# A change to a kernel

A Trainium2 kernel in raw Bass. Each change is traced through the code before it is run; then its result is given, and at the end why.

## The inputs

From the reference program:

~~~python
kernel_name = 'mk_xattn_seq_d2_seqx_r8_d16588'
_drawn_inputs = setup_inputs
def setup_inputs(seed: int=0):
    np.random.seed(seed)
    _w = jnp.asarray
    def _rec_inputs():
        import jax
        import jax.numpy as jnp
        _rk = jax.random.key(seed)
        x = -0.0002928 + 1 * jax.random.normal(jax.random.fold_in(_rk, 1), (8, 100, 128), jnp.float32)
        _lenS = 100 - jax.random.randint(jax.random.fold_in(_rk, 7), (8,), 0, max(1, 100 // 4) + 1, jnp.int32)
        _lenS2 = 1444 - jax.random.randint(jax.random.fold_in(_rk, 8), (8,), 0, max(1, 1444 // 4) + 1, jnp.int32)
        _ctx_1024P = jax.random.normal(jax.random.fold_in(_rk, 11), (8, 16, 128), jnp.float32)
        _ctx_1024c = jax.random.dirichlet(jax.random.fold_in(_rk, 511), 0.3 * jnp.ones((16,), jnp.float32), (8, 1444))
        _ctx_1024t = jnp.einsum('bsk,bkd->bsd', _ctx_1024c, _ctx_1024P)
        _ctx_1024t = _ctx_1024t * jax.lax.rsqrt(jnp.mean(jnp.square(_ctx_1024t)) + 1e-12) * 0.953939
        ctx_1024 = -1.39393e-06 + 0.999914 * (_ctx_1024t + 0.3 * jax.random.normal(jax.random.fold_in(_rk, 611), (8, 1444, 128), jnp.float32))
        return (x, ctx_1024)
    x, ctx_1024 = _rec_inputs()
    def _L0_xattn_setup():
        import jax, jax.numpy as jnp
        import numpy as np
        B, Q, KV = (2, 256, 256)
        D_MODEL = 128
        N_HEADS = 16
        D_KV = 64
        EPS = 1e-06
        key = jax.random.key(seed)
        ks = jax.random.split(key, 7)
        s = 0.02
        return {'hidden_states': jax.random.normal(ks[0], (B, Q, D_MODEL), jnp.float32), 'key_value_states': jax.random.normal(ks[1], (B, KV, D_MODEL), jnp.float32), 'wq': jax.random.normal(ks[2], (D_MODEL, N_HEADS * D_KV), jnp.float32) * s, 'wk': jax.random.normal(ks[3], (D_MODEL, N_HEADS * D_KV), jnp.float32) * s, 'wv': jax.random.normal(ks[4], (D_MODEL, N_HEADS * D_KV), jnp.float32) * s, 'wo': jax.random.normal(ks[5], (N_HEADS * D_KV, D_MODEL), jnp.float32) * s, 'norm_w': jnp.ones((D_MODEL,), jnp.float32)}
    _L0_xattn_all = _L0_xattn_setup()
    _L0_xattn_in = {k: v for k, v in _L0_xattn_all.items() if k in ('wq', 'wk', 'wv', 'wo', 'norm_w')}
    del _L0_xattn_all
    def _L1_xattn_setup():
        import jax, jax.numpy as jnp
        import numpy as np
        B, SR, SF, D = (8, 256, 256, 128)
        key = jax.random.key(seed)
        k1, k2 = jax.random.split(key)
        H_real = jax.random.normal(k1, (B, SR, D), dtype=jnp.float32)
        H_fake = jax.random.normal(k2, (B, SF, D), dtype=jnp.float32)
        return {'H_real': H_real, 'H_fake': H_fake}
    _L1_xattn_all = _L1_xattn_setup()
    _L1_xattn_in = {k: v for k, v in _L1_xattn_all.items() if k in ()}
    del _L1_xattn_all
    return {'x': x, 'ctx_1024': ctx_1024, 'L0_xattn_wq': _L0_xattn_in['wq'], 'L0_xattn_wk': _L0_xattn_in['wk'], 'L0_xattn_wv': _L0_xattn_in['wv'], 'L0_xattn_wo': _L0_xattn_in['wo'], 'L0_xattn_norm_w': _L0_xattn_in['norm_w']}
def setup_inputs(seed=0):
    import zlib
    import numpy as np
    out = dict(_drawn_inputs(seed))
    spreads = {'L0_xattn_norm_w': (1.0, 0.6)}
    factors = {'L0_xattn_wq': 2.854, 'L0_xattn_wk': 2.956}
    for name, (base, spread) in spreads.items():
        noise = np.random.default_rng([zlib.crc32(name.encode()), seed]).standard_normal(out[name].shape)
        drawn = base * np.exp(spread * noise) if base else spread * noise
        out[name] = jnp.asarray(drawn.astype(out[name].dtype))
    for name, factor in factors.items():
        out[name] = (out[name] * factor).astype(out[name].dtype)
    return out
~~~

## The kernel

This version passes the check below. Parts that the changes do not touch are left out, as marked.

~~~python
from contextlib import ExitStack
import concourse.bass as bass
from concourse import mybir
F32 = mybir.dt.float32
F32R = mybir.dt.float32r
ALU = mybir.AluOpType
ACT = mybir.ActivationFunctionType
AX = mybir.AxisListType
EPS = 1e-6
DH = 64
P = 128
QD = 32
def bass_two_cross_attentions(nc, x, ctx_in, wq, wk, wv, wo, norm_w, out):
    B, Q, D = x.shape
    S = ctx_in.shape[1]
    H = wq.shape[1] // DH
    HP = H // 2
# ... lines 18 to 27 stand in the diff
    NG = STEPS // 2
    ODD = ITEMS.index(LATE) // 2
    CHUNKS = [(0, 512), (512, 512), (1024, S - 1024)]
    NC = len(CHUNKS)
    TURN_SLOTS = [(0, 4), (4, 4), (8, 3)]
    DMA_LAG, HI_LAG, LO_LAG, PV_LAG = 3, 4, 5, 7
    TOTAL = STEPS * B + 2 * ODD + PV_LAG + 2
    LAST_LATE = STEPS * B + ITEMS.index(LATE)
    def item_at(step):
        b, s = divmod(step, STEPS)
        if step < 0 or b > B:
            return None
        item = ITEMS[s]
        return item if (1 <= b if item == LATE else b < B) else None
    def rows(item):
        return Q if item == LATE else min(P, R - P * item)
    def quadrants(item):
        return 2 if rows(item) <= 2 * QD else 4
    UPTO = []
    for step in range(STEPS * (B + 1)):
        UPTO.append((UPTO[-1] if UPTO else 0) + (item_at(step) is not None))
    def upto(step):
        return 0 if step < 0 else UPTO[min(step, len(UPTO) - 1)]
    GROUPS = [(b, g) for b in range(B + 1) for g in range(NG)
              if item_at(STEPS * b + 2 * g) is not None or item_at(STEPS * b + 2 * g + 1) is not None]
    def group_at(step, lag):
        b, s = divmod(step - lag, STEPS)
        return ((b, s // 2) if (b, s // 2) in GROUPS else None), s % 2
    def number(group):
        return GROUPS.index(group)
    def tiles(group, piece):
        b, g = group
        there = [t for t in range(2) if item_at(STEPS * b + 2 * g + t) is not None
                 and quadrants(item_at(STEPS * b + 2 * g + t)) > 2 * piece]
        return (there[0], len(there)) if there else None
    PIECES = [(group, piece) for group in GROUPS for piece in range(2) if tiles(group, piece)]
    def pieces_to(group, piece=1):
# ... lines 65 to 68 left out
    UNITS = []
    for b, g in GROUPS:
        if g != ODD:
            UNITS.append(("pair", b, g))
        else:
            if b >= 1:
                UNITS.append(("late", b - 1, g))
            if b < B:
                UNITS.append(("last", b, g))
    def unit_no(unit):
        return UNITS.index(unit) + 1
    def last_unit_no(group):
        b, g = group
        if g != ODD:
            return unit_no(("pair", b, g))
        return unit_no(("last", b, g)) if b < B else unit_no(("late", b - 1, g))
    def product_at(step):
        group, half = group_at(step, PV_LAG)
        if group is None:
            return None
        b, g = group
        if g != ODD:
            return ("pair", b, g), half, 2
        unit = ("late", b - 1, g) if half == 0 else ("last", b, g)
        return (unit, 0, 1) if unit in UNITS else None
    def finished_at(step):
        had = product_at(step - 1)
        return had[0] if had is not None and had[1] == had[2] - 1 else None
    OUT_HEADS = {(4, "B"): range(0, 4), (5, "B"): range(4, 8), (6, "B"): range(8, 12), (7, "A"): range(12, 16)}
    OUT_STEP = 7
    ROW_STEP = 8
    FIN_STEP = 4
    CTX_STEPS = [11, 12, 13]
    ODD_PAIRS = {(2, "A"): 0, (3, "A"): 1, (8, "B"): 2, (9, "A"): 3, (10, "A"): 4, (10, "B"): 5}
# ... lines 103 to 110 stand in the diff
        if b == 0:
            if place == "A" and s < HP - 1:
                yield "pair", 0, s + 1
        elif b % 2 == 1:
            if (s, place) in ODD_PAIRS and b + 1 < B:
                yield "pair", b + 1, ODD_PAIRS[s, place]
        elif (s, place) in EVEN_PAIRS and b < B:
            yield "pair", b, EVEN_PAIRS[s, place]
# ... lines 119 to 122 left out
        if (s, place) == (ROW_STEP, "A") and 1 <= b <= B:
            yield "rows", b - 1, 0
        if s in CTX_STEPS and place == "A" and b + 1 < B:
            yield "ctx", b + 1, CTX_STEPS.index(s)
    USES = [use for step in range(TOTAL) for place in "AB" for use in bank_uses(step, place)]
    def use_no(use):
        return USES.index(use) + 1
    HI_USES = [use for use in USES if use[0] in ("pair", "ctx")]
    def hi_no(use):
        return HI_USES.index(use) + 1
# ... lines 133 to 139 stand in the diff
        def sem(name):
            return stack.enter_context(nc.semaphore(name))
        ident = sb("ident", [P, P])
        lo_rows = sb("lo_rows", [P, 1])
        hi_rows = sb("hi_rows", [P, 1])
        norm_col = sb("norm_col", [P, 1])
        x_T = sb("x_T", [P, B * Q])
        xn_T = sb("xn_T", [P, B * Q])
        wqk = sb("wqk", [P, H * D])
        wvo = sb("wvo", [P, H * D])
        q_hi = sb("q_hi", [P, 2, R], F32R)
        q_lo = sb("q_lo", [P, 2, R], F32R)
        ctx_raw = sb("ctx_raw", [P, SLOTS, D])
        c_hi = [sb(f"c_hi{i}", [P, SLOTS, D], F32R) for i in range(2)]
        c_lo = [sb(f"c_lo{i}", [P, FULL, D], F32R) for i in range(2)]
# ... lines 155 to 167 stand in the diff
        x1_lo = sb("x1_lo", [P, Q], F32R)
        x1_rows = sb("x1_rows", [P, D])
        late_T = sb("late_T", [P, Q])
        result = sb("result", [P, D])
        blocks = sb("blocks", [P, 2, 2, 4, SLOTS, QD])
        with ExitStack() as early:
# ... lines 174 to 177 left out
            x_sq = staged("x_sq", [P, B, D])
            wqT = staged("wqT", [P, HP * D])
            wkT = staged("wkT", [P, HP * D])
            x_rows = staged("x_rows", [P, B, D])
            xn_rows = staged("xn_rows", [P, B, D])
            stats = staged("stats", [P, 7, B])
            staged("gap", [P, H * D - 7 * B])
            wv_sb = staged("wv_sb", [P, H * DH])
            wo_sb = staged("wo_sb", [P, HP, D])
            wvT = staged("wvT", [P, HP * D])
        turned_p = sb("turned_p", [P, 5, 8, SLOTS, QD], F32R)
        LO_REGIONS = [0, 1, 3]
        HI_REGIONS = [2, 4]
        def lo_region(group):
            return LO_REGIONS[number(group) % 3]
# ... lines 193 to 197 left out
        ps_o = ps("ps_o", 1)
# ... lines 199 to 212 left out
        consts_ready = sem("consts_ready")
# ... lines 214 to 232 left out
        wvo_ready = sem("wvo_ready")
# ... lines 234 to 241 left out
        exped = sem("exped")
        tail_hi = sem("tail_hi")
        tail_split = sem("tail_split")
        block_turned = sem("block_turned")
        landed = [[sem(f"landed{piece}_{i}") for i in range(2)] for piece in range(2)]
        rounded = sem("rounded")
        remainder = sem("remainder")
        product = sem("product")
# ... lines 250 to 259 stand in the diff
        c_hi_done = sem("c_hi_done")
        c_lo_done = sem("c_lo_done")
        stack_steps = sem("stack_steps")
        tail_masked = sem("tail_masked")
        o_normed = sem("o_normed")
        x1_hi_done = sem("x1_hi_done")
        x1_split = sem("x1_split")
        stored = sem("stored")
        def need(eng, semaphore, value):
            if value > 0:
                eng.wait_ge(semaphore, value)
# ... lines 271 to 274 left out
        def cT_main(cT, c):
            j0, nj = TURN_SLOTS[c]
            return cT[:, 0:MAIN].rearrange("p (b j i) -> p j b i", b=4, i=QD)[:, j0:j0 + nj]
        def ps_main(bank, c):
            return bank[:, 0:P * TURN_SLOTS[c][1]].rearrange("p (j b i) -> p j b i", b=4, i=QD)
        def cT_tail(cT):
            return cT[:, MAIN:S]
        def ps_tail(bank):
            return bank[:, P * TURN_SLOTS[NC - 1][1]:P * TURN_SLOTS[NC - 1][1] + TAIL]
# ... lines 284 to 289 stand in the diff
            def load_ctx(b):
# ... lines 291 to 297 stand in the diff
                half = slice(512 * i, 512 * (i + 1))
                sp.dma_start(wq_sb[:, half], wq[:, half]).then_inc(wq_loaded[i], 16)
                sp.dma_start(wk_sb[:, half], wk[:, half]).then_inc(wk_loaded[i], 16)
                if i == 0:
                    sp.dma_start(norm_col[:, :], norm_w.rearrange("(d a) -> d a", a=1)).then_inc(norm_loaded, 16)
                    sp.wait_ge(consts_begun, 1)
                    load_ctx(0)
            sp.dma_start(wv_sb[:, :], wv).then_inc(wvo_loaded, 16)
            sp.dma_start(wo_sb[:, :, :], wo.rearrange("(g e) d -> e g d", e=P)).then_inc(wvo_loaded, 16)
            def spread(group):
                b, g = group
                n = number(group)
                sp.wait_ge(block_turned, 2 * upto(STEPS * b + 2 * g + 1))
                if n >= 3:
                    sp.wait_ge(product, last_unit_no(GROUPS[n - 3]))
                elif n == 2:
                    sp.wait_ge(wvo_ready, 4)
# ... lines 315 to 360 stand in the diff
                    else:
                        sp.wait_ge(ctx0_turned, NC)
                    sp.wait_ge(c_lo_done, 3 * (b + 1))
                    sp.wait_ge(stack_steps, 3 * (b + 1))
                    load_ctx(b + 1)
                if s == STORE_STEP and b >= 2:
                    sp.wait_ge(bank_read, use_no(("final", b - 2, 0)))
                    sp.dma_start(out[b - 2, :, :], result[0:Q, :]).then_inc(stored, 16)
            sp.wait_ge(bank_read, use_no(("final", B - 1, 0)))
            sp.dma_start(out[B - 1, :, :], result[0:Q, :]).then_inc(stored, 16)
            sp.wait_ge(stored, 16 * B)
        @block.gpsimd
        def _(pool):
            pool.memset(ident[:, :], 0.0).then_inc(ident_begun, 1)
            pool.wait_ge(ident_begun, 1)
            pool.affine_select(out=ident[:, :], in_=ident[:, :], compare_op=ALU.not_equal, fill=1.0,
                               base=0, pattern=[[-1, P]], channel_multiplier=1).then_inc(ident_ready, 1)
            pool.memset(ctx_raw[:, FULL, :], 0.0).then_inc(consts_begun, 1)
            pool.memset(lo_rows[:, :], 1.0).then_inc(consts_begun, 1)
            for i in range(2):
# ... lines 381 to 394 stand in the diff
                pool.tensor_copy(tail_a[:, :].bitcast(F32R), raw).then_inc(stack_steps, 1)
                pool.wait_ge(stack_steps, 3 * b + 1)
                pool.tensor_tensor(dst, raw, tail_a[:, :], ALU.subtract).then_inc(stack_steps, 1)
                pool.wait_ge(stack_steps, 3 * b + 2)
                pool.tensor_scalar(tail_a[:, :], tail_a[:, :], hi_rows[:, 0:1], None, ALU.mult)\
                    .then_inc(tail_masked, 1)
                pool.tensor_scalar(dst, dst.bitcast(F32), lo_rows[:, 0:1], None, ALU.mult)\
                    .then_inc(tail_masked, 1)
                pool.wait_ge(tail_masked, 2 * (b + 1))
                pool.tensor_tensor(dst, tail_a[:, :], dst.bitcast(F32), ALU.add)\
                    .then_inc(stack_steps, 1)
            pool.wait_ge(ctx_loaded, 16 * 4)
            stack_tail(0)
            def split_tail(step):
                item = item_at(step)
                if item is None:
# ... lines 411 to 422 stand in the diff
                    return
                t0, nt = tiles(group, piece)
                def part(region):
                    return turned_p[:, region].rearrange("p (t a) s j -> p t a (s j)", t=2)[
                        :, t0:t0 + nt, 2 * piece:2 * piece + 2, 0:FULL * QD]
# ... lines 428 to 436 stand in the diff
                        pool.wait_ge(product, unit_no(("late", b - 2, ODD)))
                    pool.wait_ge(ctx_loaded, 64 * (b + 1))
                    stack_tail(b)
                if s == ROW_STEP and 1 <= b < B:
                    pool.wait_ge(bank_read, use_no(("out", b - 1, 0)))
                    pool.tensor_copy(x1_hi[:, :], x1_T[:, :]).then_inc(x1_hi_done, 1)
                    pool.wait_ge(x1_hi_done, b)
                    pool.tensor_tensor(x1_lo[:, :], x1_T[:, :], x1_hi[:, :].bitcast(F32),
                                       ALU.subtract).then_inc(x1_split, 1)
        @block.scalar
        def _(act):
            def copy_wqT(half):
                act.wait_ge(wT_turned, 2 * half + 1)
                act.activation(wqT[:, 512 * half:512 * (half + 1)], WEIGHT_BANKS[0], ACT.Copy).then_inc(wqT_copied, 1)
            def copy_wkT(half):
                act.wait_ge(wT_turned, 2 * half + 2)
                act.activation(wkT[:, 512 * half:512 * (half + 1)], WEIGHT_BANKS[1], ACT.Copy).then_inc(wkT_copied, 1)
            def copy_wqk(k):
                i, bank = WQK_BANKS[k]
                act.wait_ge(wqk_made, k + 1)
                act.activation(wqk[:, 512 * i:512 * (i + 1)], bank, ACT.Copy,
# ... lines 458 to 472 left out
            for c in range(NC):
                act.wait_ge(ctx0_turned, c + 1)
                t = act.activation(cT_main(cT_hi[0], c), ps_main(CTX0_BANKS[c], c), ACT.Copy)
                if c == NC - 1:
                    t = act.activation(cT_tail(cT_hi[0]), ps_tail(CTX0_BANKS[c]), ACT.Copy)
                t.then_inc(ctx0_hi, 1)
            act.wait_ge(pair0_made, 1)
            act.activation(of_pair(q_hi, 0), in_bank(PAIR0_BANK), ACT.Copy).then_inc(pair0_hi, 1)
            for i in range(2):
                act.wait_ge(x_turned, i + 1)
                act.activation(x_T[:, 400 * i:400 * (i + 1)], (ps_o, ps_m)[i][:, 0, 0:400], ACT.Copy)\
                    .then_inc(xT_copied, 1)
            def round_bank(step, place):
                b, s = divmod(step, STEPS)
                for use in bank_uses(step, place):
                    what, bb, k = use
                    if what == "pair":
                        act.wait_ge(bank_made, use_no(use))
                        act.activation(of_pair(q_hi, k), in_bank(ps_m[:, 0]), ACT.Copy).then_inc(bank_hi, 1)
                    elif what == "ctx":
                        act.wait_ge(bank_made, use_no(use))
                        t = act.activation(cT_main(cT_hi[bb % 2], k), ps_main(ps_m[:, 0], k), ACT.Copy)
                        if k == NC - 1:
                            t = act.activation(cT_tail(cT_hi[bb % 2]), ps_tail(ps_m[:, 0]), ACT.Copy)
                        t.then_inc(bank_hi, 1)
            def exponential(step):
                item = item_at(step)
                if item is None:
                    return
# ... lines 502 to 510 stand in the diff
                n = number(group)
                t0, nt = tiles(group, piece)
                def part(region):
                    return turned_p[:, region].rearrange("p (t a) s j -> p t (a s j)", t=2)[
                        :, t0:t0 + nt, 2 * RUN * piece:2 * RUN * (piece + 1)]
                act.wait_ge(landed[piece][n % 2], landed_value(group, piece))
                if n >= 2:
                    act.wait_ge(product, last_unit_no(GROUPS[n - 2]))
                act.activation(part(hi_region(group)), part(lo_region(group)).bitcast(F32), ACT.Copy)\
                    .then_inc(rounded, 1)
# ... lines 521 to 534 stand in the diff
                if s == OUT_STEP and b == B:
                    act.wait_ge(bank_read, use_no(("out", B - 1, 0)))
                    act.activation(x1_hi[:, :], x1_T[:, :], ACT.Copy).then_inc(x1_hi_done, 1)
                round_bank(step, "A")
                exponential(step)
                round_bank(step, "B")
# ... lines 541 to 546 stand in the diff
                if s in SPLIT_STEPS and 1 <= b < B:
                    if s == SPLIT_STEPS[0]:
                        act.wait_ge(ctx_loaded, 64 * (b + 1))
                        if b >= 2:
                            act.wait_ge(product, unit_no(("late", b - 2, ODD)))
                    round_ctx(b, SPLIT_STEPS.index(s))
                if step in WVT_STEPS:
                    i = WVT_STEPS[step]
                    act.wait_ge(wvT_turned, i + 1)
                    act.activation(wvT[:, 512 * i:512 * (i + 1)], ps_o[:, 0], ACT.Copy).then_inc(wvT_copied, 1)
                if step in WVO_STEPS:
                    i = WVO_STEPS[step]
                    act.wait_ge(wvo_made, i + 1)
                    act.activation(wvo[:, 512 * i:512 * (i + 1)], ps_o[:, 0], ACT.Copy).then_inc(wvo_ready, 1)
        @block.vector
        def _(dve):
# ... lines 563 to 568 left out
            dve.tensor_scalar(stats[0:Q, 1, :], stats[0:Q, 0, :], 1.0 / D, EPS, ALU.mult, ALU.add)\
                .then_inc(x_meansq, 1)
            dve.wait_ge(x_root, 1)
            dve.reciprocal(stats[0:Q, 3, :], stats[0:Q, 2, :]).then_inc(x_newton, 1)
# ... lines 573 to 598 left out
            def read_bank(step, place):
                for use in bank_uses(step, place):
                    what, bb, k = use
                    if what == "pair":
                        dve.wait_ge(bank_hi, hi_no(use))
                        lo_part(of_pair(q_lo, k), in_bank(ps_m[:, 0]), of_pair(q_hi, k)).then_inc(bank_read, 1)
                    elif what == "ctx":
                        dve.wait_ge(bank_hi, hi_no(use))
                        hi, lo = cT_hi[bb % 2], cT_lo[bb % 2]
                        t = lo_part(cT_main(lo, k), ps_main(ps_m[:, 0], k), cT_main(hi, k))
                        if k == NC - 1:
                            t = lo_part(cT_tail(lo), ps_tail(ps_m[:, 0]), cT_tail(hi))
                        t.then_inc(bank_read, 1)
                    elif what == "out":
                        dve.wait_ge(bank_made, use_no(use))
                        dve.wait_ge(xT_copied, 2)
                        dve.tensor_tensor(x1_T[:, :], ps_m[:, 0, 0:Q], x_T[:, bb * Q:(bb + 1) * Q],
                                          ALU.add).then_inc(bank_read, 1)
                        if bb == B - 1:
                            dve.wait_ge(x1_hi_done, B)
                            lo_part(x1_lo[:, :], x1_T[:, :], x1_hi[:, :]).then_inc(x1_split, 1)
                    elif what == "rows":
                        dve.wait_ge(bank_made, use_no(use))
                        dve.tensor_copy(x1_rows[0:Q, :], ps_m[0:Q, 0, 0:D]).then_inc(bank_read, 1)
                    elif what == "final":
                        dve.wait_ge(bank_made, use_no(use))
                        dve.wait_ge(late_inverted, bb + 1)
# ... lines 626 to 661 stand in the diff
                if item is None:
                    return
                m, s = rows(item), step % STEPS
                dve.wait_ge(scored, upto(step))
                dve.tensor_reduce(neg_max[0:m, s:s + 1], score_tile(step, m), AX.X, ALU.max,
                                  negate=True).then_inc(maxed, 1)
            def turn_blocks(step):
                item = item_at(step)
                if item is None:
                    return
                b, s = divmod(step, STEPS)
                group, t = (b, s // 2), s % 2
                n = number(group)
                m = QD * quadrants(item)
                dst = blocks[0:m, n % 2, t, :, :, :].rearrange("p k s j -> p k (s j)")
                if n >= 2:
                    for piece in range(2):
                        if tiles(GROUPS[n - 2], piece) is not None:
                            dve.wait_ge(landed[piece][n % 2], landed_value(GROUPS[n - 2], piece))
                dve.wait_ge(exped, upto(step))
                dve.transpose(dst[:, :, 0:FULL * QD],
                              probs[step % 2][0:m, 0:MAIN].rearrange("p (k n) -> p k n", k=4))\
                    .then_inc(block_turned, 1)
                dve.wait_ge(tail_split, upto(step))
                dve.transpose(dst[:, :, FULL * QD:RUN], tails[step % 2][0:m, :].rearrange("p (k n) -> p k n", k=4))\
# ... lines 687 to 711 stand in the diff
                if unit is not None:
                    take_out(unit)
# ... lines 714 to 726 stand in the diff
            def turn_weights(half):
                for i, (src, loaded) in enumerate(((wq_sb, wq_loaded), (wk_sb, wk_loaded))):
                    pe.wait_ge(loaded[half], 16)
                    if half == 1:
                        pe.wait_ge(ctx0_lo, i + 1)
                    for j in range(4):
                        g = 4 * half + j
                        t = pe.transpose(WEIGHT_BANKS[i][:, P * j:P * (j + 1)], src[:, P * g:P * (g + 1)], ident[:, :])
                    t.then_inc(wT_turned, 1)
            def make_wqk(k):
# ... lines 737 to 739 left out
                for j in range(4):
                    h = 2 * (4 * (i % 2) + j) + i // 2
                    at = slice(DH * (h % 2), DH * (h % 2) + DH)
                    blk = slice(P * (h // 2), P * (h // 2) + P)
                    t = pe.matmul(bank[:, P * j:P * (j + 1)], wqT[at, blk], wkT[at, blk],
                                  start=True, stop=True)
                t.then_inc(wqk_made, 1)
            def turn_x(src, half, done):
                for j in range(4):
                    t = pe.transpose((ps_o, ps_m)[half][:, 0, Q * j:Q * (j + 1)], src[0:Q, 4 * half + j, :],
# ... lines 750 to 757 left out
            for half in range(2):
                make_wqk(half)
                pe.wait_ge(xn_ready, 4 * (half + 1))
                turn_x(xn_rows, half, xn_turned)
            def turn_ctx(dst, c):
                j0, nj = TURN_SLOTS[c]
# ... lines 764 to 774 left out
            for half in range(2):
                pe.wait_ge(xnT_copied, half + 1)
                turn_x(x_rows, half, x_turned)
            def scores(step):
                item = item_at(step)
# ... lines 780 to 789 left out
                else:
                    even, pair = b - b % 2, -(-(P * item + m) // (2 * Q)) - 1
                    if (even, pair) == (0, 0):
                        pe.wait_ge(pair0_lo, 1)
                    else:
                        pe.wait_ge(bank_read, use_no(("pair", even, pair)))
# ... lines 796 to 801 left out
                for c, (c0, w) in enumerate(CHUNKS):
                    if step == 0:
                        pe.wait_ge(ctx0_lo, c + 1)
                    dst = ps_s[0:m, NC * (step % 2) + c, 0:w]
# ... lines 806 to 811 left out
            def write_bank(step, place):
                b, s = divmod(step, STEPS)
                for use in bank_uses(step, place):
                    what, bb, k = use
                    if what == "pair":
# ... lines 817 to 819 left out
                        make_pair(bb, k, ps_m[:, 0]).then_inc(bank_made, 1)
                    elif what == "ctx":
                        bank_free(use)
                        if k == 0:
                            pe.wait_ge(ctx_loaded, 64 * (bb + 1))
                        turn_ctx(ps_m[:, 0], k).then_inc(bank_made, 1)
                    elif what == "rows":
                        bank_free(use)
                        pe.transpose(ps_m[0:Q, 0, 0:D], x1_T[:, :], ident[:, :]).then_inc(bank_made, 1)
                    elif what == "final":
                        bank_free(use)
                        pe.wait_ge(product_out, unit_no(("late", bb, ODD)) - normed_before(("late", bb, ODD)))
                        pe.transpose(ps_m[0:Q, 0, 0:D], late_T[:, :], ident[:, :]).then_inc(bank_made, 1)
                heads = OUT_HEADS.get((s, place))
                if heads and 1 <= b <= B:
# ... lines 835 to 837 left out
                    pe.wait_ge(o_normed, NG * b if heads[-1] == H - 1 else NG * (b - 1) + NG - 2)
                    for h in heads:
                        t = pe.matmul(ps_m[:, 0, 0:Q], wvo[:, head_cols(h)], o_norm[:, Q * h:Q * (h + 1)],
                                      start=(h == 0), stop=(h == H - 1))
                    if heads[-1] == H - 1:
                        t.then_inc(bank_made, 1)
            def normed_before(unit):
                return len([u for u in UNITS[:unit_no(unit)] if u[0] != "late"])
            def out_waits(unit):
# ... lines 847 to 858 stand in the diff
                had = product_at(step)
                if had is None:
                    return
                unit, part, parts = had
                what, bb, g = unit
                group = (bb + 1, g) if what == "late" else (bb, g)
                cp = bb % 2
                lo, hi = lo_region(group), hi_region(group)
                todo = []
                if what == "pair":
                    dst = ps_o[:, 0, 0:2 * P]
                    for j in range(FULL):
                        todo += [(dst, c_hi[cp][:, j, :], turned_p[:, hi, :, j, :]),
# ... lines 872 to 877 stand in the diff
                    both = ps_o[:, 0, 0:2 * w]
                    own = ps_o[:, 0, 0:w] if hi < lo else ps_o[:, 0, w:2 * w]
                    at, by = min(hi, lo), abs(hi - lo)
                    for j in range(FULL):
# ... lines 882 to 887 stand in the diff
                    out_waits(unit)
# ... lines 889 to 894 stand in the diff
                    t.then_inc(product, 1)
            for step in range(TOTAL):
                scores(step)
                if step == 0:
                    turn_weights(1)
# ... lines 900 to 906 left out
                if step in WVT_STEPS:
# ... lines 908 to 913 left out
                    for j in range(4):
                        g = 4 * i + j
                        t = pe.transpose(ps_o[:, 0, P * j:P * (j + 1)], wv_sb[:, P * g:P * (g + 1)], ident[:, :])
                    t.then_inc(wvT_turned, 1)
                if step in WVO_STEPS:
# ... lines 919 to 921 left out
                    else:
                        pe.wait_ge(wvo_ready, i)
                    for j in range(4):
                        h = 2 * (4 * (i % 2) + j) + i // 2
                        at = slice(DH * (h % 2), DH * (h % 2) + DH)
# ... lines 927 to 948 left out
~~~

## The check

Each version is built for the chip and then run in the instruction-level simulator with its race detector on. The run must end, and the outputs must be finite and agree with the reference within bounds. A version can fail by a data race, a semaphore race, a deadlock, NaN or inf, wrong values, a read of memory that it has not written, or a refusal by the build. The simulator fills memory that was never written with NaN and refuses most reads of bytes that still belong to an earlier tile.

## Change 1, to the kernel above

~~~diff
--- before.py
+++ after.py
@@ -18,10 +18,11 @@
     R = H * Q
     FULL = S // P
     TAIL = S - FULL * P
+    TW = TAIL + 1
     MAIN = FULL * P
     SLOTS = FULL + 1
     RUN = SLOTS * QD
-    assert D == P and 3 * TAIL <= P and R % 2 == 0 and B % 2 == 0 and R == 12 * P + 64 and Q > 96
+    assert D == P and 3 * TW <= P and R % 2 == 0 and B % 2 == 0 and R == 12 * P + 64 and Q > 96
     LATE = -1
     ITEMS = [0, 1, 2, 3, 4, 5, 6, 7, 8, 9, LATE, 12, 10, 11]
     STEPS = len(ITEMS)
@@ -103,8 +104,10 @@
     EVEN_PAIRS = {(0, "A"): 6, (1, "A"): 7}
     SPLIT_STEPS = [4, 5, 6]
     SPLIT_SLOTS = [(0, 4), (4, 8), (8, 11)]
-    STACK_STEP = 5
-    LOAD_STEP = 8
+    LO_STEPS = [5, 6, 7]
+    CTX0_LO_STEPS = [0, 1, 2]
+    STACK_STEP = 8
+    LOAD_STEP = 9
     STORE_STEP = 5
     def bank_uses(step, place):
         b, s = divmod(step, STEPS)
@@ -133,7 +136,6 @@
     def head_cols(h):
         at = (h % 2) * HP + h // 2
         return slice(P * at, P * (at + 1))
-    scratch = nc.dram_tensor("denominator_rows", [B, R], F32).ap()
     with ExitStack() as stack:
         def sb(name, shape, dt=F32):
             return stack.enter_context(nc.sbuf_tensor(name, shape, dt))
@@ -155,13 +157,14 @@
         cT_hi = [sb(f"cT_hi{i}", [P, S], F32R) for i in range(2)]
         cT_lo = [sb(f"cT_lo{i}", [P, S], F32R) for i in range(2)]
         tail_a = sb("tail_a", [P, D])
-        probs = [sb(f"probs{i}", [P, S]) for i in range(2)]
+        probs = [sb(f"probs{i}", [P, S + 1]) for i in range(2)]
         tails = [sb(f"tails{i}", [P, P]) for i in range(2)]
         neg_max = sb("neg_max", [P, STEPS])
         sums = sb("sums", [P, STEPS])
-        rinv = sb("rinv", [P, STEPS])
-        rinv_row = sb("rinv_row", [P, 2, 2 * P])
-        o_part = sb("o_part", [P, P])
+        late_rinv = sb("late_rinv", [P, 1])
+        ones_rows = sb("ones_rows", [P, D])
+        rinv_ones = sb("rinv_ones", [P, D], F32R)
+        o_part = sb("o_part", [P, 2 * P])
         o_norm = sb("o_norm", [P, R])
         x1_T = sb("x1_T", [P, Q])
         x1_hi = sb("x1_hi", [P, Q], F32R)
@@ -250,10 +253,10 @@
         product_part = sem("product_part")
         product_out = sem("product_out")
         narrow_raw = sem("narrow_raw")
+        ones_begun = sem("ones_begun")
+        ones_ready = sem("ones_ready")
         inverted = sem("inverted")
         late_inverted = sem("late_inverted")
-        rinv_stored = sem("rinv_stored")
-        rinv_row_loaded = [sem(f"rinv_row_loaded{i}") for i in range(2)]
         bank_made = sem("bank_made")
         bank_hi = sem("bank_hi")
         bank_read = sem("bank_read")
@@ -284,6 +287,15 @@
         def score_tile(step, m):
             at = NC * (step % 2)
             return ps_s[0:m, at:at + NC, :].rearrange("p b n -> p (b n)")[:, 0:S]
+        MOVES = [(a // 2, a, k) for a in range(4) for k in range(4)]
+        ACT_MOVES = [(3, 1), (3, 2), (3, 3)]
+        def move(group, piece, a, k):
+            n = number(group)
+            t0, nt = tiles(group, piece)
+            src = blocks[QD * a:QD * (a + 1), n % 2, t0:t0 + nt, k, :, :]
+            dst = turned_p[QD * k:QD * (k + 1), lo_region(group), :, :, :]\
+                .rearrange("p (t a) s j -> p t a (s j)", t=2)[:, t0:t0 + nt, a, :]
+            return dst.bitcast(F32), src.rearrange("p t s j -> p t (s j)")
         block = stack.enter_context(nc.Block())
         @block.sync
         def _(sp):
@@ -291,7 +303,7 @@
                 main = ctx_in[b:b + 1, 0:MAIN, :].rearrange("a (p j) d -> p (a j) d", j=FULL)
                 sp.dma_start(ctx_raw[:, 0:FULL, :], main).then_inc(ctx_loaded, 16)
                 for k in range(3):
-                    sp.dma_start(ctx_raw[k * TAIL:(k + 1) * TAIL, FULL, :], ctx_in[b, MAIN:S, :])\
+                    sp.dma_start(ctx_raw[k * TW:k * TW + TAIL, FULL, :], ctx_in[b, MAIN:S, :])\
                         .then_inc(ctx_loaded, 16)
             sp.dma_start(x_rows[0:Q, :, :], x.rearrange("b q d -> q b d")).then_inc(x_loaded, 16)
             for i in range(2):
@@ -315,46 +327,14 @@
                 elif n == 0:
                     sp.wait_ge(wqk_ready, 4)
                     sp.wait_ge(xT_copied, 2)
-                for piece in range(2):
-                    if tiles(group, piece) is None:
-                        continue
-                    t0, nt = tiles(group, piece)
-                    for a in (2 * piece, 2 * piece + 1):
-                        for k in range(4):
-                            src = blocks[QD * a:QD * (a + 1), n % 2, t0:t0 + nt, k, :, :]
-                            dst = turned_p[QD * k:QD * (k + 1), lo_region(group), :, :, :]\
-                                .rearrange("p (t a) s j -> p t a (s j)", t=2)[:, t0:t0 + nt, a, :]
-                            sp.dma_start(dst.bitcast(F32), src.rearrange("p t s j -> p t (s j)"))\
-                                .then_inc(landed[piece][n % 2], 16)
-            def store_rinv(b, g):
-                n = NG * b + g
-                r0 = P * ITEMS[2 * g] if g != ODD else P * ITEMS[2 * g + 1]
-                sp.wait_ge(inverted, n + 1)
-                if g != ODD:
-                    sp.dma_start(scratch[b:b + 1, r0:r0 + 2 * P].rearrange("a (t p) -> p (a t)", p=P),
-                                 rinv[:, 2 * g:2 * g + 2],
-                                 allow_slow_non_contiguous=True).then_inc(rinv_stored, 16)
-                else:
-                    sp.dma_start(scratch[b:b + 1, r0:R].rearrange("a p -> p a"),
-                                 rinv[0:R - r0, 2 * g + 1:2 * g + 2],
-                                 allow_slow_non_contiguous=True).then_inc(rinv_stored, 16)
-            def load_rinv(b, g):
-                n = NG * b + g
-                r0 = P * ITEMS[2 * g] if g != ODD else P * ITEMS[2 * g + 1]
-                w = 2 * P if g != ODD else R - r0
-                sp.wait_ge(rinv_stored, 16 * (n + 1))
-                need(sp, o_normed, n - 1)
-                sp.dma_start(rinv_row[:, n % 2, 0:w], scratch[b:b + 1, r0:r0 + w].to_broadcast([P, w]))\
-                    .then_inc(rinv_row_loaded[n % 2], 16)
+                for piece, a, k in MOVES:
+                    if tiles(group, piece) is not None and (a, k) not in ACT_MOVES:
+                        sp.dma_start(*move(group, piece, a, k)).then_inc(landed[piece][n % 2], 16)
             for step in range(TOTAL):
                 b, s = divmod(step, STEPS)
                 group, half = group_at(step, DMA_LAG)
                 if group is not None and half == 0:
-                    if group[0] < B:
-                        store_rinv(*group)
                     spread(group)
-                    if group[0] < B:
-                        load_rinv(*group)
                 if s == LOAD_STEP and b + 1 < B:
                     if b:
                         sp.wait_ge(bank_made, use_no(("ctx", b, NC - 1)))
@@ -381,14 +361,23 @@
                 pool.memset(tails[i][:, :], 0.0).then_inc(consts_begun, 1)
             pool.wait_ge(consts_begun, 4)
             pool.affine_select(out=lo_rows[:, :], in_=lo_rows[:, :], compare_op=ALU.is_ge, fill=0.0,
-                               base=-TAIL, pattern=[[0, 1]], channel_multiplier=1).then_inc(consts_ready, 1)
+                               base=-TW, pattern=[[0, 1]], channel_multiplier=1).then_inc(consts_ready, 1)
             pool.wait_ge(consts_ready, 1)
             pool.affine_select(out=lo_rows[:, :], in_=lo_rows[:, :], compare_op=ALU.is_ge, fill=0.0,
-                               base=2 * TAIL - 1, pattern=[[0, 1]], channel_multiplier=-1).then_inc(consts_ready, 1)
+                               base=2 * TW - 1, pattern=[[0, 1]], channel_multiplier=-1).then_inc(consts_ready, 1)
             pool.wait_ge(consts_ready, 2)
             pool.tensor_scalar(hi_rows[:, :], lo_rows[:, :], -1.0, 1.0, ALU.mult, ALU.add)\
                 .then_inc(consts_ready, 1)
             pool.wait_ge(consts_ready, 3)
+            pool.memset(ones_rows[:, :], 0.0).then_inc(ones_begun, 1)
+            pool.wait_ge(ones_begun, 1)
+            pool.affine_select(out=ones_rows[:, :], in_=ones_rows[:, :], compare_op=ALU.not_equal, fill=1.0,
+                               base=-TAIL, pattern=[[0, D]], channel_multiplier=1).then_inc(ones_begun, 1)
+            pool.wait_ge(ones_begun, 2)
+            pool.affine_select(out=ones_rows[:, :], in_=ones_rows[:, :], compare_op=ALU.not_equal, fill=1.0,
+                               base=-(2 * TW + TAIL), pattern=[[0, D]], channel_multiplier=1).then_inc(ones_begun, 1)
+            pool.wait_ge(ones_begun, 3)
+            pool.tensor_copy(rinv_ones[:, :], ones_rows[:, :]).then_inc(ones_ready, 1)
             def stack_tail(b):
                 raw = ctx_raw[:, FULL, :]
                 dst = c_hi[b % 2][:, FULL, :]
@@ -411,12 +400,12 @@
                     return
                 m, k = rows(item), upto(step)
                 t = tails[step % 2]
-                src = probs[step % 2][0:m, MAIN:S]
-                pool.wait_ge(exped, k)
+                src = probs[step % 2][0:m, MAIN:S + 1]
+                pool.wait_ge(inverted, k)
                 for c in range(2):
-                    pool.tensor_copy(t[0:m, c * TAIL:(c + 1) * TAIL].bitcast(F32R), src).then_inc(tail_hi, 1)
+                    pool.tensor_copy(t[0:m, c * TW:(c + 1) * TW].bitcast(F32R), src).then_inc(tail_hi, 1)
                 pool.wait_ge(tail_hi, 2 * k)
-                pool.tensor_tensor(t[0:m, 2 * TAIL:3 * TAIL].bitcast(F32R), src, t[0:m, 0:TAIL],
+                pool.tensor_tensor(t[0:m, 2 * TW:3 * TW].bitcast(F32R), src, t[0:m, 0:TW],
                                    ALU.subtract).then_inc(tail_split, 1)
             def take_remainder(group, piece):
                 if group is None or tiles(group, piece) is None:
@@ -428,9 +417,18 @@
                 lo, hi = part(lo_region(group)), part(hi_region(group))
                 pool.wait_ge(rounded, pieces_to(group, piece))
                 pool.tensor_tensor(lo, lo.bitcast(F32), hi.bitcast(F32), ALU.subtract).then_inc(remainder, 1)
+            def ctx_lo(b, part):
+                j0, j1 = SPLIT_SLOTS[part]
+                pool.wait_ge(c_hi_done, 3 * b + part + 1)
+                pool.tensor_tensor(c_lo[b % 2][:, j0:j1, :], ctx_raw[:, j0:j1, :],
+                                   c_hi[b % 2][:, j0:j1, :].bitcast(F32), ALU.subtract).then_inc(c_lo_done, 1)
             for step in range(TOTAL):
                 b, s = divmod(step, STEPS)
                 split_tail(step - 1)
+                if step in CTX0_LO_STEPS:
+                    ctx_lo(0, CTX0_LO_STEPS.index(step))
+                if s in LO_STEPS and 1 <= b < B:
+                    ctx_lo(b, LO_STEPS.index(s))
                 take_remainder(*group_at(step, LO_LAG))
                 if s == STACK_STEP and 1 <= b < B:
                     if b >= 2:
@@ -502,9 +500,21 @@
                 m, s = rows(item), step % STEPS
                 act.wait_ge(maxed, upto(step))
                 need(act, block_turned, 2 * upto(step - 2))
-                act.activation(probs[step % 2][0:m, :], score_tile(step, m), ACT.Exp,
+                act.activation(probs[step % 2][0:m, 0:S], score_tile(step, m), ACT.Exp,
                                bias=neg_max[0:m, s:s + 1],
                                accum_out=sums[0:m, s:s + 1]).then_inc(exped, 1)
+            def spread_rest(group, half):
+                if group is None or half == 1 or tiles(group, 1) is None:
+                    return
+                b, g = group
+                n = number(group)
+                act.wait_ge(block_turned, 2 * upto(STEPS * b + 2 * g + 1))
+                if n >= 3:
+                    act.wait_ge(product, last_unit_no(GROUPS[n - 3]))
+                elif n == 2:
+                    act.wait_ge(wvo_ready, 4)
+                for a, k in ACT_MOVES:
+                    act.dma_start(*move(group, 1, a, k)).then_inc(landed[1][n % 2], 16)
             def round_piece(group, piece):
                 if group is None or tiles(group, piece) is None:
                     return
@@ -521,14 +531,15 @@
             def round_ctx(b, part):
                 j0, j1 = SPLIT_SLOTS[part]
                 act.activation(c_hi[b % 2][:, j0:j1, :], ctx_raw[:, j0:j1, :], ACT.Copy).then_inc(c_hi_done, 1)
+            def copy_part(unit):
+                first, w = {"pair": (2 * P, 2 * P), "late": (P, Q), "last": (2 * QD, 4 * QD)}[unit[0]]
+                act.wait_ge(product, unit_no(unit))
+                act.activation(o_part[:, 0:w], ps_o[:, 0, first:first + w], ACT.Copy).then_inc(product_part, 1)
             for step in range(TOTAL):
                 b, s = divmod(step, STEPS)
                 unit = finished_at(step)
-                if unit is not None and unit[0] != "pair":
-                    w = Q if unit[0] == "late" else 2 * QD
-                    half = P if unit[0] == "late" else 2 * QD
-                    act.wait_ge(product, unit_no(unit))
-                    act.activation(o_part[:, 0:w], ps_o[:, 0, half:half + w], ACT.Copy).then_inc(product_part, 1)
+                if unit is not None:
+                    copy_part(unit)
                 if step == 0:
                     copy_wqT(1)
                     copy_wkT(1)
@@ -541,6 +552,7 @@
                 if step == 0:
                     copy_wqk(2)
                     copy_wqk(3)
+                spread_rest(*group_at(step, DMA_LAG))
                 round_piece(*group_at(step, HI_LAG))
                 if step < 3:
                     round_ctx(0, step)
@@ -626,36 +638,32 @@
                         if bb:
                             dve.wait_ge(stored, 16 * bb)
                             dve.wait_ge(bank_read, use_no(("rows", bb, 0)))
-                        at = ITEMS.index(LATE)
                         dve.scalar_tensor_tensor(out=result[0:Q, :], in0=ps_m[0:Q, 0, 0:D],
-                                                 scalar=rinv[0:Q, at:at + 1],
+                                                 scalar=late_rinv[0:Q, 0:1],
                                                  in1=x1_rows[0:Q, :], op0=ALU.mult, op1=ALU.add)\
                             .then_inc(bank_read, 1)
             def take_out(unit):
                 what, b, g = unit
                 dve_count = unit_no(unit)
                 if what == "late":
-                    dve.wait_ge(product_part, len([u for u in UNITS[:dve_count] if u[0] != "pair"]))
+                    dve.wait_ge(product_part, dve_count)
                     dve.tensor_tensor(late_T[:, :], ps_o[:, 0, 0:Q], o_part[:, 0:Q], ALU.add)\
                         .then_inc(product_out, 1)
                     return
-                n = NG * b + g
                 if g == 0 and b:
                     dve.wait_ge(bank_made, use_no(("out", b - 1, 0)))
                 if what == "pair":
-                    dve.wait_ge(product, dve_count)
-                    dve.wait_ge(rinv_row_loaded[n % 2], 16 * (n // 2 + 1))
+                    dve.wait_ge(product_part, dve_count)
                     r0 = P * ITEMS[2 * g]
-                    dve.tensor_tensor(o_norm[:, r0:r0 + 2 * P], ps_o[:, 0, 0:2 * P], rinv_row[:, n % 2, :],
+                    dve.tensor_tensor(o_norm[:, r0:r0 + 2 * P], ps_o[:, 0, 0:2 * P], o_part[:, :],
                                       ALU.mult).then_inc(o_normed, 1)
                 else:
-                    dve.wait_ge(product_part, len([u for u in UNITS[:dve_count] if u[0] != "pair"]))
+                    dve.wait_ge(product_part, dve_count)
                     w = 2 * QD
                     dve.tensor_tensor(o_part[:, 0:w], ps_o[:, 0, 0:w], o_part[:, 0:w], ALU.add)\
                         .then_inc(narrow_raw, 1)
                     dve.wait_ge(narrow_raw, b + 1)
-                    dve.wait_ge(rinv_row_loaded[n % 2], 16 * (n // 2 + 1))
-                    dve.tensor_tensor(o_norm[:, R - w:R], o_part[:, 0:w], rinv_row[:, n % 2, 0:w],
+                    dve.tensor_tensor(o_norm[:, R - w:R], o_part[:, 0:w], o_part[:, w:2 * w],
                                       ALU.mult).then_inc(o_normed, 1)
             def maximum(step):
                 item = item_at(step)
@@ -687,25 +695,13 @@
                     .then_inc(block_turned, 1)
             def invert(step):
                 item = item_at(step)
-                b, s = divmod(step, STEPS)
-                g = s // 2
                 if item is None:
                     return
+                m, s = rows(item), step % STEPS
+                dve.wait_ge(exped, upto(step))
+                dve.reciprocal(probs[step % 2][0:m, S:S + 1], sums[0:m, s:s + 1]).then_inc(inverted, 1)
                 if item == LATE:
-                    dve.wait_ge(exped, upto(step))
-                    dve.reciprocal(rinv[0:Q, s:s + 1], sums[0:Q, s:s + 1]).then_inc(late_inverted, 1)
-                elif s % 2 == 1 and g != ODD:
-                    dve.wait_ge(exped, upto(step))
-                    dve.reciprocal(rinv[:, s - 1:s + 1], sums[:, s - 1:s + 1]).then_inc(inverted, 1)
-                elif s % 2 == 1:
-                    dve.wait_ge(exped, upto(step))
-                    m = rows(item)
-                    dve.reciprocal(rinv[0:m, s:s + 1], sums[0:m, s:s + 1]).then_inc(inverted, 1)
-            def ctx_lo(b, part):
-                j0, j1 = SPLIT_SLOTS[part]
-                dve.wait_ge(c_hi_done, 3 * b + part + 1)
-                dve.tensor_tensor(c_lo[b % 2][:, j0:j1, :], ctx_raw[:, j0:j1, :],
-                                  c_hi[b % 2][:, j0:j1, :].bitcast(F32), ALU.subtract).then_inc(c_lo_done, 1)
+                    dve.reciprocal(late_rinv[0:m, :], sums[0:m, s:s + 1]).then_inc(late_inverted, 1)
             for step in range(TOTAL):
                 b, s = divmod(step, STEPS)
                 unit = finished_at(step)
@@ -714,13 +710,9 @@
                 maximum(step)
                 read_bank(step, "A")
                 if step:
+                    invert(step - 1)
                     turn_blocks(step - 1)
-                    invert(step - 1)
                 read_bank(step, "B")
-                if step < 3:
-                    ctx_lo(0, step)
-                if s in SPLIT_STEPS and 1 <= b < B:
-                    ctx_lo(b, SPLIT_STEPS.index(s))
         @block.tensor
         def _(pe):
             pe.wait_ge(ident_ready, 1)
@@ -847,12 +839,11 @@
                 i = UNITS.index(unit)
                 if i == 0:
                     pe.wait_ge(wvo_ready, 4)
+                    pe.wait_ge(ones_ready, 1)
                     return
                 had = UNITS[i - 1]
                 if had[0] == "late":
                     pe.wait_ge(product_out, unit_no(had) - normed_before(had))
-                elif had[0] == "last":
-                    pe.wait_ge(narrow_raw, had[1] + 1)
                 else:
                     pe.wait_ge(o_normed, normed_before(had))
             def products(step):
@@ -872,6 +863,7 @@
                                  (dst, c_lo[cp][:, j, :], turned_p[:, hi, :, j, :]),
                                  (dst, c_hi[cp][:, j, :], turned_p[:, lo, :, j, :])]
                     todo.append((dst, c_hi[cp][:, FULL, :], turned_p[:, hi, :, FULL, :]))
+                    rinv = (ps_o[:, 0, 2 * P:4 * P], rinv_ones[:, :], turned_p[:, hi, :, FULL, :])
                 else:
                     t0, nq = (0, 4) if what == "late" else (4, 2)
                     w = QD * nq
@@ -882,6 +874,7 @@
                         todo += [(both, c_hi[cp][:, j, :], turned_p[:, at:at + by + 1:by, t0:t0 + nq, j, :]),
                                  (own, c_lo[cp][:, j, :], turned_p[:, hi, t0:t0 + nq, j, :])]
                     todo.append((own, c_hi[cp][:, FULL, :], turned_p[:, hi, t0:t0 + nq, FULL, :]))
+                    rinv = (ps_o[:, 0, 2 * w:3 * w], rinv_ones[:, :], turned_p[:, hi, t0:t0 + nq, FULL, :])
                 cut = [len(todo) * k // parts for k in range(parts + 1)]
                 if part == 0:
                     pe.wait_ge(remainder, pieces_to(group))
@@ -889,6 +882,8 @@
                     if g == 0:
                         pe.wait_ge(c_lo_done, 3 * (bb + 1))
                         pe.wait_ge(stack_steps, 3 * (bb + 1))
+                    if what != "late":
+                        pe.matmul(*rinv, start=True, stop=True)
                 for i in range(cut[part], cut[part + 1]):
                     t = pe.matmul(*todo[i], start=(i == 0), stop=(i == len(todo) - 1))
                 if part == parts - 1:
~~~

### Trace

1. The diff, in order.
 - TW = 37; the assert becomes 3*TW <= P (111).
 - LO_STEPS [5,6,7], CTX0_LO_STEPS [0,1,2], STACK_STEP 5→8, LOAD_STEP 8→9.
 - The DRAM scratch, rinv and rinv_row go. late_rinv, ones_rows and rinv_ones arrive; probs has S+1 columns; o_part is 256 wide.
 - Semaphores ones_begun and ones_ready arrive; rinv_stored and rinv_row_loaded go.
 - MOVES/ACT_MOVES split the block DMAs between SP and ACT.
 - Context tails load at rows 37k.
 - Pool builds the ones rows, splits 37 columns, and takes over ctx_lo.
 - ACT gains spread_rest and copies part of ps_o for every unit.
 - DVE inverts into probs column S, before turn_blocks.
 - PE adds a matmul giving 1/sum in ps_o, and out_waits changes.

2. Sizes: B=8, Q=100, S=1444, FULL=11, TAIL=36, MAIN=1408, STEPS=14, PV_LAG=7, ODD=5. The ctx tails occupy rows 0–35, 37–72, 74–109. Do rows 36, 73 and 110 add junk? `pool.memset(ctx_raw[:, FULL, :], 0.0)` zeroes them before load_ctx(0), which waits `consts_begun, 1`, and no printed DMA writes them afterwards. The 1/sum column therefore adds 0 to the ordinary products.

3. Ones and masks: lo_rows is 1 on rows 37..73. ones_rows is 1 at row 36 and row 74+36=110. Tail columns 36 and 110 hold the high and low parts of 1/sum, so the product over the FULL slot broadcasts their sum to all 128 output partitions. Each ones_rows op waits on the previous one through ones_begun 1, 2, 3, and PE waits ones_ready before unit 0. Values and ordering agree.

4. PSUM: for a pair, dst is columns 0–255 and rinv is 256–511, exactly one bank. The rinv matmul has start=True, then todo[0] has start=True in the same bank. The Trainium skill's PSUM page says such a start clears bits, not data, so columns 256–511 survive. For "last", w=64: both covers 0–127 and rinv 128–191. copy_part takes 64–191, and o_part[:, 64:128] is the reciprocal. For "late", copy_part takes 128–227, as before. DVE reads one PSUM input plus o_part from SBUF, which is legal.

5. Could o_part be overwritten too early? ACT's copy waits product for its unit, and PE starts that unit after o_normed or product_out of the previous one. Those increments are on DVE's last reads, so the reuse is ordered.

6. Column S of probs: invert(step) waits exped and writes [0:m, S]; Pool waits inverted before reading MAIN:S+1. On reuse two items later DVE has already waited tail_split for the earlier item. Exp covers only 0:S and waits block_turned. No unordered access appears. late_rinv is written at DVE step 14b+11 and read by the final for bb=b-1 at about step 14(b+1)+4; before the next write DVE waits `bank_made` of the next "out" use, which PE makes only after waiting for the final's `bank_read`.

7. Moves: piece 1 has a=2,3 with k=0..3, eight transfers. SP issues five and ACT three, all +16 on landed[1][n%2], the same total as before. spread_rest repeats SP's waits on block_turned, product and wvo_ready, so source and destination are protected on the ACT queue too.

8. Pool's new ctx_lo timing, b=1: parts run at Pool steps 19, 20, 21. c_hi_done values 4, 5, 6 come from ACT steps 18, 19, 20. Pool step 21 starts with split_tail(20), needing inverted upto(20), issued by DVE at step 21 after maximum(21). That needs scores(21). PE issues scores(21) at the head of its step 21, and the "out" bank that DVE's read_bank(21, "A") waits for comes ahead of products, so c_lo_done reaches 6 even if PE then blocks in products. This closes with no step to spare.

9. Now STACK_STEP=8. stack_tail(1) runs at Pool step 22. Who needs it first? product_at(21): step-lag = 14, so b=1, s=0, group (1,0), half 0, unit ("pair",1,0), part 0 of 2. At part 0 with g==0, PE executes `pe.wait_ge(stack_steps, 3 * (bb + 1))`, that is 6. stack_tail(0) before the loop gave 3. The other three come only from stack_tail(1).

10. Can Pool reach stack_tail(1) while PE stands at that wait? Pool step 22 begins with `split_tail(step - 1)`, split_tail(21). Step 21 is b=1, s=7, item 7, which exists, so Pool waits `inverted` at upto(21). DVE supplies it from `invert(step - 1)` in its step 22, which comes after `maximum(step)`. maximum(22) is item 8 and waits `scored, upto(22)`. That count needs scores(22), which PE issues at the top of its step 22, behind the products of step 21 where it waits.

11. Does something let one party escape? The wait on inverted cannot be met by another increment: one per item, and item 21's is missing. DVE cannot reorder maximum(22) behind invert(21) on its FIFO queue. PE waits in its own instruction stream, so scores(22) is not issued. finished_at(22) has half 0 of 2, so take_out adds nothing. The old STACK_STEP=5 put the stack at Pool step 19, needing only scores(19), well before step 21; the old code therefore had no cycle.

12. The call site of products is among the left-out lines 900 to 906. The definition uses product_at(step), while ACT and DVE consume finished_at(step), which is product_at(step-1), at the start of the following step. The printed parts thus place products(step) in PE's step, after scores(step). The cycle rests on that placement.

13. LOAD_STEP 9 for b=0: SP waits stack_steps 3 and c_lo_done 3, both reached by Pool step 2. ctx 1 loads in time for ACT step 18, so the run gets as far as step 21.

14. Weighing: the arithmetic, PSUM layout and reuse orders close. The cycle PE(stack_steps 6) → Pool(inverted for item 21) → DVE(scored for item 22) → PE holds on every schedule and comes before any output is stored. The forecast is a hang in batch 1, at PE step 21.

Verdict before the run: it deadlocks (chance of passing: 7 in 100).

### Result

The version deadlocked.

~~~text
DeadlockException: Deadlock detected!
simulate(): machine quiescent with 55 timeline(s) still parked — deadlock:
  core 0 I-1164: parked on SemWait { wait: SyncWait { sync_type: semaphore, id: 154, ant_name: Some("inverted"), wait_mode: sem_ge_imm, wait_value: Some(21), wait_reg: None }, receive_overhead_ns: 35 }
  core 0 I-218: parked on SemWait { wait: SyncWait { sync_type: semaphore, id: 141, ant_name: Some("block_turned"), wait_mode: sem_ge_imm, wait_value: Some(42), wait_reg: None }, receive_overhead_ns: 0 }
  core 0 I-2202: parked on SemWait { wait: SyncWait { sync_type: semaphore, id: 137, ant_name: Some("maxed"), wait_mode: sem_ge_imm, wait_value: Some(22), wait_reg: None }, receive_overhead_ns: 4 }
[cut]
~~~

## Trying a fix

Steps 9 to 11 of the trace found it. The printed `inverted` 21 is Pool's `split_tail(21)`, `block_turned` 42 is SP's `spread` of (1, 3), `maxed` 22 is ACT's `exponential(22)`; the rest is cut. `STACK_STEP = 8` is the fault; the stack must precede `split_tail(21)`.

~~~diff
--- before.py
+++ after.py
@@ -107,5 +107,5 @@
     LO_STEPS = [5, 6, 7]
     CTX0_LO_STEPS = [0, 1, 2]
-    STACK_STEP = 8
+    STACK_STEP = 7
     LOAD_STEP = 9
     STORE_STEP = 5
~~~

The message puts Pool at `inverted` 21, so it had already passed step 21. With `STACK_STEP = 7` the stack runs there, after `ctx_lo(1, 2)`, and `stack_steps` reaches 6 without item 21. For b >= 2 the late product comes at step 14b+3, early enough. `LOAD_STEP = 9` still follows the stack. The remaining risk is a race or wrong value in later batches that the hang hid, mostly around the ACT moves and the reciprocal column. Chance of passing: 84 in 100.

The patched version passed the check.

The patched version passed, but was not run on a chip. The run confirms that the cycle is gone and shows no race or wrong value of the kind that the forecast feared. The patch cures the fault and gives up one step of the stack's delay. It leaves no later step to spare: `stack_tail(b)` now shares Pool's step with `ctx_lo(b, 2)`, the last that Pool can finish while PE's products of the same step are held. No second place needed mending.

## Why change 1 failed

The rule comes from the code: every wait needs a producer that is not queued behind the waiter, on its own engine or through others.

Two edits combine. Before, `split_tail` waited on `exped`, and item 21's needs only `scores(21)`, which PE has issued ahead of the held products. The stack also came at Pool step 19. A chip would hang too. The Trainium skill's debugging page names unsatisfiable semaphore waits as a cause of hangs.

The trace in hindsight. The forecast was right, and steps 9 and 10 decided it. Step 11 is false on the old code, "needing only scores(19)": there Pool step 19 ran `split_tail(18)` on `exped` 18, which needs `scores(18)`. Steps 9 to 11 also leave out that the move from `exped` to `inverted` was needed for the cycle. Step 7 does not treat SP's n == 0 waits, which `spread_rest` lacks; the passing run reported no fault there. Step 12 rested on the left-out call of `products`; the deadlock supports its placement. Step 8's finding that `c_lo_done` reaches 6 agrees with Pool being parked after its step 21.

To carry over. When a producer is moved to a later step of an in-order engine loop, or a wait ahead of it is switched to a later semaphore, follow each wait ahead of it back through the other engines. Check that none needs an instruction queued behind the consumer.
